# Deformable convolution, per-image attention and a top-two mixture of experts

A Trainium2 kernel in raw Bass, and a series of changes to it. Each change is traced through the code, then its result is given.

The kernel runs in two stages: `conv_stage` computes a deformable convolution over eight images, and `token_stage` runs attention, a gate and the chosen experts on the resulting tokens. In `token_stage` the images go in four couples: the tensor engine projects, scores and ranks into four PSUM tensors of two banks each, the scalar engine takes exponentials and copies, and the vector engine does reductions and gate choices. The Pool queue then scatters every token twice into `rows` in DRAM, 32 indirect DMAs in all. The sync engine loads expert tiles back into a ring of 12 buffers, and a loop of `STEPS` steps transposes each tile, multiplies it by expert weights and sends the products to `parts`. The same PSUM banks serve attention first and the expert steps later, and counting semaphores order every hand-over between engines.

## The inputs

The reference program's inputs, by name, type and shape:

~~~text
x: float32 [8, 16, 16, 64]
L0_conv_dw_w: float32 [3, 3, 1, 64]
L0_conv_dw_b: float32 [64]
L0_conv_om_w: float32 [64, 216]
L0_conv_om_b: float32 [216]
L0_conv_vp_w: float32 [64, 64]
L0_conv_vp_b: float32 [64]
L0_conv_op_w: float32 [64, 64]
L1_attn_Wq: float32 [64, 64]
L1_attn_bq: float32 [64]
L1_attn_Wk: float32 [64, 64]
L1_attn_bk: float32 [64]
L1_attn_Wv: float32 [64, 64]
L1_attn_bv: float32 [64]
L1_ffn_gate_w: float32 [64, 16]
L1_ffn_gate_b: float32 [16]
L1_ffn_w1: float32 [16, 64, 128]
L1_ffn_w2: float32 [16, 64, 128]
L1_ffn_w3: float32 [16, 128, 64]
~~~

## The kernel

This version passes the check below. Parts that the changes do not touch are left out, as marked.

~~~python
from contextlib import ExitStack
import concourse.bass as bass
from concourse import mybir
F32 = mybir.dt.float32
F32R = mybir.dt.float32r
BF16 = mybir.dt.bfloat16
I32 = mybir.dt.int32
U32 = mybir.dt.uint32
ALU = mybir.AluOpType
ACT = mybir.ActivationFunctionType
AX_X = mybir.AxisListType.X
P = 128
IMAGES, H, W, C = 8, 16, 16, 64
PIX = H * W
TT = IMAGES * PIX // P
TPI = PIX // P
GROUPS = 8
GC = C // GROUPS
TAPS = 9
OFFSETS = 2 * TAPS
OMJ = 3 * TAPS
DUO = 2
DUOS = GROUPS // DUO
QUADS = 4
SLABS = IMAGES // 2
SELS = 9
ROWS = 120
BANK = 512
PAIRS = (TAPS + 1) // 2
BATCHES = TAPS
WPI = 2 * BATCHES
TRING, PROD, LAG = 3, 4, 1
EXPERTS, HIDDEN = 16, 128
SCALE = float(C) ** -0.5
GN_EPS, LN_EPS = 1e-5, 1e-5
COUPLES = IMAGES // 2
CAP = IMAGES * PIX
DEAD = EXPERTS * CAP
ROW = C + 2
STEPS = (2 * CAP - EXPERTS) // P + EXPERTS
BLANK = 16 * ROW
BLANKS = 9
def positive(value):
    return not isinstance(value, int) or value > 0
def count(eng, value):
    return value if isinstance(value, int) else eng.snap(value)
def spread(ap, dim, n):
    ap = ap.unsqueeze(dim)
    return ap.broadcast_to([n if k == dim else size for k, size in enumerate(ap.shape)])
KEEP = {"pair": P, "fold": 2 * 32, "rows": DUO, "vp_w": 2 * C, "vp_bias": 2 * DUO * GC, "op_w": C, "dw": TAPS,
        "dw_bias": 1, "om_b": QUADS, "kernel_at": QUADS}
START = {"om_w": QUADS * P, "sel": SELS * P, "grid": QUADS * PIX}
KEEP_COLS, START_COLS = sum(KEEP.values()), sum(START.values())
def columns(pack):
    ends, end = [], 0
    for width in pack.values():
        ends.append(slice(end, end + width))
        end += width
    return ends
def conv_stage(nc, d, t_tok, pack, pack_in, slots, blank_in):
    with ExitStack() as ctx:
        def sb(name, shape, dt=F32, where=ctx):
            return where.enter_context(nc.sbuf_tensor(name, shape, dt))
        def sem(name):
            return ctx.enter_context(nc.semaphore(name))
# ... lines 66 to 110 left out
        ps_t = [ctx.enter_context(nc.psum_tensor(f"ps_t{i}", [P, 2, BANK], F32)) for i in range(TRING)]
        ps_d = ctx.enter_context(nc.psum_tensor("ps_d", [P, BANK], F32))
        ps_m = ctx.enter_context(nc.psum_tensor("ps_m", [P, BANK], F32))
# ... lines 114 to 152 left out
        Y, X, M = 0, 1, 2
        REPS = [(Y, 0), (M, 0), (Y, 1), (M, 1), (X, 0), (Y, 2), (M, 2), (Y, 3), (M, 3), (Y, 4), (M, 4),
                (X, 1), (X, 2), (X, 3)]
        JOBS = [("om", 0), ("om", 1), ("v", 0)] + [("rep", r) for r in range(len(REPS))]
        JOBS.insert(2 * LAG + 1, ("out", 0))
        RESIDUAL_AT = 2 * LAG + 1
        TAPS_AT = (4, 5, 7, 8, 10, 11, 13, 14, 16)
        XV_AT = 6
        FIRST = [(Y, 0), (M, 0), (X, 0), (Y, 1), (M, 1), (X, 1), (Y, 2),
                 (M, 2), (X, 2), (Y, 3), (M, 3), (X, 3), (M, 4), (Y, 4)]
        BY_ACT = [job for job in FIRST if job[0] == Y or job == (X, 3)]
        BY_DVE = [job for job in FIRST if job not in BY_ACT]
        TURNED = 2
        FIRST_B = PAIRS - TURNED
        def first_bank(r):
            return ps_m[:, :] if r % 7 == 6 else ps_t[r % 7 // 2][:, r % 7 % 2, :]
        def outs(n, r):
            return len(REPS) * n + r - len(BY_DVE)
        def pair_taps(k):
            return slice(2 * k, min(2 * k + 2, TAPS))
        def product(w, par):
            return prod[(WPI * par + w) % PROD]
        block = ctx.enter_context(nc.Block())
        @block.sync
        def _(sp):
            sp.dma_start(x_turned[:, :, :, :].rearrange("p s y x -> p (s y x)"), d["x_turned"]).then_inc(x_in, 16)
            sp.dma_start(keep[:, :], d["keep"]).then_inc(keep_in, 16)
            sp.dma_start(start[:, :], d["start"]).then_inc(start_in, 16)
            sp.dma_start(t_tok[:, :, :], xview).then_inc(tokens_in, 16)
            sp.dma_start(pack[:, :], d["attention"]).then_inc(pack_in, 16)
            def blank_slots(first, last):
                view = slots[0:DEAD, :].rearrange("(p r) c -> p (r c)", p=P).rearrange("p (j a b) -> p j a b", a=2, b=BLANK)
                for j in range(first, last):
                    sp.dma_start(view[:, j, :, :], spread(blank[:, :], 1, 2)).then_inc(blank_in, 16)
            def fill(n, par):
                used = count(sp, WPI * (n - 1))
                if positive(used):
                    sp.wait_ge(weighted, used)
                for k in range(PAIRS):
                    sp.wait_ge(a_done, PAIRS * n + k + 1)
                    for m in range(DUOS):
                        src = a[32 * m:32 * m + 32, pair_taps(k), :]
                        sp.dma_start(a_rep[par][:, m, pair_taps(k), :],
                                     src.unsqueeze(1).broadcast_to([32, 4, src.shape[1], PIX]))\
                          .then_inc(a_filled[k][m // 2], 16)
            sp.wait_ge(blanked, 1)
            blank_slots(0, 3)
            fill(0, 0)
            blank_slots(3, 5)
            fill(1, 1)
            blank_slots(5, 8)
            sp.dma_start(slots[DEAD:DEAD + P, :], blank[:, 0:ROW]).then_inc(blank_in, 16)
            with sp.Fori(1, IMAGES // 2) as it:
                for par in range(2):
                    fill(2 * it + par, par)
# ... lines 208 to 237 left out
            def output(i, free_sem, free):
                pe.wait_ge(d_copied, i + 1)
                pe.wait_ge(free_sem, free)
                for t in range(TPI):
                    for h in range(2):
                        mm = pe.matmul(ps_m[:, t * C:(t + 1) * C],
                                       d_sb[:, h * PIX + t * P:h * PIX + (t + 1) * P], op_w,
                                       start=h == 0, stop=h == 1)
                mm.then_inc(out_ps, 1)
# ... lines 247 to 271 left out
            def replicate(r, n, free_sem, free):
                kind, k = REPS[r]
                pe.wait_ge(free_sem, free)
                if r in (0, 5):
                    pe.wait_ge(om_low, 2 * n + (1 if r == 0 else 2))
                spread_out(kind, k, ps_m[:, :])
            def emptied(t):
                for r in (7 + 2 * t, 8 + 2 * t):
                    if FIRST[r] in BY_ACT:
                        pe.wait_ge(rep_out, BY_ACT.index(FIRST[r]) + 1)
                    else:
                        pe.wait_ge(first_out, BY_DVE.index(FIRST[r]) + 1)
# ... lines 284 to 329 left out
            def freed(s, n):
                kind, r = JOBS[s]
                if kind == "om":
                    return om_copied, 2 * n + r + 1
                return rep_out, outs(n, r + 1)
# ... lines 335 to 396 left out
            def values_in(s):
                act.wait_ge(xn_ready, s + 1)
                if positive(s):
                    act.wait_ge(v_ps, s)
                act.activation(xv[:, :, :, :], spread(inner(s), 2, DUO), ACT.Copy).then_inc(xv_ready, 1)
# ... lines 402 to 410 left out
            def high_offsets(half, n):
                act.wait_ge(om_copied, 2 * n + half + 1)
                if positive(len(REPS) * n):
                    act.wait_ge(rep_ps, len(REPS) * n)
                act.activation(om_r[0:ROWS, 2 * half:2 * half + 2, :], om_f[0:ROWS, 2 * half:2 * half + 2, :],
                               ACT.Copy).then_inc(om_high, 1)
# ... lines 417 to 438 left out
            def hat(r, n, par):
                kind, k = REPS[r]
                act.wait_ge(rep_out, outs(n, r + 1))
                for dst, done in ((a, a_hat), (b[par], b_done))[kind:(2 if k == PAIRS - 1 else kind + 1)]:
                    v = dst[:, pair_taps(k), :]
                    act.activation(v, v, ACT.Relu, bias=1.0, scale=-1.0).then_inc(done, 1)
            def copy_d(i):
                act.wait_ge(reduced, BATCHES * (i + 1))
                if positive(i):
                    act.wait_ge(out_ps, i)
                act.activation(d_sb[:, :], ps_d[:, :], ACT.Copy).then_inc(d_copied, 1)
# ... lines 450 to 603 left out
            def first_abs(k):
                dve.wait_ge(rep_ps, FIRST.index((X, k)) + 1)
                dve.tensor_scalar(b[0][:, pair_taps(k), :].rearrange("p t x -> p (t x)").bitcast(I32),
                                  first_bank(FIRST.index((X, k))).bitcast(I32), 0x7FFFFFFF, None, ALU.bitwise_and)\
                   .then_inc(first_out, 1)
            def first_turn(k):
                dve.wait_ge(first_out, BY_DVE.index((X, k)) + 1)
                v = b[0][:, pair_taps(k), :]
                dve.tensor_scalar(v, v, 1.0, 1.0, ALU.min, ALU.subtract).then_inc(first_hat, 1)
# ... lines 613 to 627 left out
        def _(pool):
            pool.memset(minus_half[:, :], -0.5).then_inc(zeroed, 1)
            pool.memset(xpad[:, :, :, :], 0.0).then_inc(zeroed, 1)
            pool.memset(blank[:, :], 1.0).then_inc(blanked, 1)
            pool.wait_ge(zeroed, 2)
            pool.wait_ge(gn_steps, 5)
            pool.tensor_tensor(grstd[:, :], gvar_eps[:, :], minus_half[:, :], ALU.pow).then_inc(gn_pow, 1)
            def low_offsets(half, n):
                if half == 0 and positive(n):
                    pool.wait_ge(a_done, PAIRS * n)
                pool.wait_ge(om_high, 2 * n + half + 1)
                q = slice(2 * half, 2 * half + 2)
                pool.tensor_tensor(om_r[64:ROWS, q, :], om_f[64:ROWS, q, :], om_r[64:ROWS, q, :].bitcast(F32),
                                   ALU.subtract).then_inc(om_low, 1)
            def tables(n, par, slab):
                pool.wait_ge(keep_in, 16)
                pool.wait_ge(om_low, 2 * n + 2)
                pool.wait_ge(v_done, slab + 1)
                if positive(WPI * (n - 1)):
                    pool.wait_ge(sampled, WPI * (n - 1))
                for j in range(DUO):
                    op = pool.tensor_tensor(vt[par][:, :, j, :, :].rearrange("p h y c -> p y h c"),
                                            v_sb[:, :, par, j, :].rearrange("p y (h c) -> p y h c", h=2),
                                            spread(spread(spread(rows[:, j], 1, H), 2, 2), 3, 4), ALU.mult)
                op.then_inc(vt_ready, 1)
            def masked(k, n, par):
                pool.wait_ge(a_hat, PAIRS * n + k + 1)
                if isinstance(n, int) and n == 0:
                    pool.wait_ge(first_out, BY_DVE.index((M, k)) + 1)
                v = a[:, pair_taps(k), :]
                wide = 2 if k < PAIRS - 1 else 1
                pool.tensor_tensor(v, v, mask[(PAIRS * par + k) % 2][:, 0:wide, :], ALU.mult).then_inc(a_done, 1)
            def image(n, par, slab):
                low_offsets(0, n)
                low_offsets(1, n)
                tables(n, par, slab)
                for k in range(PAIRS):
                    masked(k, n, par)
            image(0, 0, 0)
            image(1, 1, 0)
            image(2, 0, 1)
            with pool.Fori(1, IMAGES // 2 - 1) as it:
                image(2 * it + 1, 1, it)
                image(2 * it + 2, 0, it + 1)
            image(IMAGES - 1, 1, SLABS - 1)
ATTENTION = {"q_w": P, "k_w": P, "v_w": P, "v_bias": P, "gate_w": 2 * EXPERTS, "gate_bias": EXPERTS, "ident": P,
             "ones": P, "before": P, "q_bias": 1, "k_bias": 1, "expert_row": EXPERTS, "expert_at": EXPERTS,
             "step_at": 1, "step_row": 1}
ATTENTION_COLS = sum(ATTENTION.values())
def token_stage(nc, d, out, t_tok, pack, pack_in, rows, parts, blank_in):
    K = 2 * TPI
    RING, WRING = 12, 6
    LOADS = 4
    CHUNKS = 2 * COUPLES
    HALF = K // 2
    LN_STEPS = 2 * K + 1
    GATE_STEPS = 2 * K + 3
    with ExitStack() as ctx:
        def sb(name, shape, dt=F32):
            return ctx.enter_context(nc.sbuf_tensor(name, shape, dt))
        def ps(name):
            return ctx.enter_context(nc.psum_tensor(name, [P, 2, BANK], F32))
        def sem(name):
            return ctx.enter_context(nc.semaphore(name))
        two = range(2)
        at = {n: pack[:, cols] for n, cols in zip(ATTENTION, columns(ATTENTION))}
        ident, ones, q_bias, k_bias = at["ident"], at["ones"], at["q_bias"], at["k_bias"]
        minus_half = sb("minus_half2", [P, K])
        stats = [sb(f"ln_stats{s}", [P, K, 6]) for s in two]
        moments = [sb(f"ln_moments{s}", [P, COUPLES, K, 2]) for s in two]
        var_eps = [sb(f"ln_var{s}", [P, COUPLES, K]) for s in two]
        rstd = [sb(f"ln_rstd{s}", [P, COUPLES, K]) for s in two]
        normed = [sb(f"ln_out{s}", [P, TPI, 2, C]) for s in two]
        xt = [sb(f"xt{s}", [P, TPI * P]) for s in two]
        q_s = sb("q_s", [P, PIX])
        k_s = sb("k_s", [P, PIX])
        v_sb = [sb(f"v_tok{b}", [P, TPI, 2, C + 1]) for b in two]
        top = sb("score_max", [P, K])
        ntop = sb("score_nmax", [P, K])
        prob = sb("prob", [P, 2, TPI, PIX])
        prob_t = sb("prob_t", [P, 2, TPI, PIX])
        rsum = sb("prob_rsum", [P, K])
        logit = sb("logit", [P, K, EXPERTS])
        top8 = sb("top8", [P, K, 8])
        idx8 = sb("idx8", [P, K, 8], U32)
        gap = sb("gap", [P, K])
        gap_exp = sb("gap_exp", [P, K])
# ... lines 715 to 717 left out
        hots = sb("hots", [P, K, EXPERTS])
        tally = sb("tally", [P, COUPLES, EXPERTS])
        pick = sb("pick", [P, K, 2, EXPERTS])
        slot_f = sb("slot_f", [P, K, 2])
        slot_at = sb("slot_at", [P, TT, 2], I32)
        stage = sb("stage", [P, TT, 2, ROW])
        full = sb("full", [P, EXPERTS], I32)
        tiles = sb("tiles", [P, EXPERTS], I32)
        flat = sb("flat", [P, EXPERTS])
        ends = sb("ends", [P, EXPERTS])
        skip = sb("skip", [P, EXPERTS])
        past = sb("past", [P, EXPERTS])
        skipped = sb("skipped", [P, EXPERTS])
        sums = sb("sums", [P, 2])
        cols = sb("cols", [P, 2])
        table = sb("table", [2, P], I32)
        x_in = [sb(f"x_in{b}", [P, C + ROW]) for b in range(RING)]
        w_in = [sb(f"w_in{b}", [P, HIDDEN + C]) for b in range(WRING)]
        xs = [sb(f"xs{b}", [P, P]) for b in two]
        gated = [sb(f"gated{b}", [P, P]) for b in two]
        hidden = [sb(f"hidden{b}", [P, P]) for b in two]
        y_sb = [sb(f"y_sb{b}", [P, C]) for b in range(RING)]
        both = [sb(f"both{b}", [P, HALF, 2, C]) for b in range(CHUNKS)]
        added = [sb(f"added{b}", [P, HALF, C]) for b in range(CHUNKS)]
        bank_xv, bank_s, bank_p, bank_go = ps("ps_xv"), ps("ps_s"), ps("ps_p"), ps("ps_go")
        ps_x = [bank_xv[:, 0, 0:PIX], bank_go[:, 0, 0:PIX]]
        ps_qk = bank_xv[:, 0, :].rearrange("p (w x) -> p w x", w=2)
        ps_v = bank_xv[:, 1, 0:2 * P]
        ps_c = bank_xv[:, 1, 0:EXPERTS]
        ps_tab = bank_xv[0:2, 1, P:2 * P]
        ps_s = bank_s[:, :, :].rearrange("p i (t x) -> p i t x", t=TPI)
        ps_p = bank_p[:, :, :].rearrange("p i (k x) -> p i k x", k=TPI)
        ps_g = bank_go[:, 0, 0:K * EXPERTS]
        ps_r = bank_go[:, 0, K * EXPERTS:2 * K * EXPERTS]
        ps_o = bank_go[:, 1, 0:K * (C + 1)].rearrange("p (k c) -> p k c", k=K)
        ps_xt = [bank_xv[:, b, 0:P] for b in two]
        ps_h1 = [bank_s[:, b, 0:P] for b in two]
        ps_h2 = [bank_p[:, b, 0:P] for b in two]
        ps_y = [bank_go[:, b, 0:C] for b in two]
        cleared = sem("cleared2")
        ln_stat = [sem(f"ln_stat{s}") for s in two]
        ln_pow = [sem(f"ln_pow{s}") for s in two]
        ln_done = [sem(f"ln_done{s}") for s in two]
        x_ps = [sem(f"x_ps{s}") for s in two]
        x_done = [sem(f"x_done{s}") for s in two]
        qk_ps = sem("qk_ps")
        v_ps = sem("v_ps2")
        q_done = sem("q_done")
        k_done = sem("k_done")
        v_done = sem("v_done2")
        s_ps = sem("s_ps")
        max_step = sem("max_step")
        exp_done = sem("exp_done")
        p_ps = sem("p_ps")
        p_done = sem("p_done")
        o_ps = sem("o_ps")
        rsum_done = sem("rsum_done")
        res_done = sem("res_done")
        g_ps = sem("g_ps")
        g_step = sem("g_step")
        gap_done = sem("gap_done")
        gap_expd = sem("gap_expd")
        hots_done = sem("hots_done")
        tallied = sem("tallied")
        r_ps = sem("r_ps")
        pick_step = sem("pick_step")
        slot_step = sem("slot_step")
        slot_done = sem("slot_done")
        share_step = sem("share_step")
        share_done = sem("share_done")
        staged = sem("staged")
        placed = sem("placed")
        c_ps = sem("c_ps")
        tab_step = sem("tab_step")
        cols_done = sem("cols_done")
        tab_ps = sem("tab_ps")
        tab_done = sem("tab_done")
        x_here = [sem(f"x_here{b}") for b in range(RING)]
        w_here = [sem(f"w_here{b}") for b in range(WRING)]
        sent = [sem(f"sent{b}") for b in range(RING)]
        xt_ps = sem("xt_ps")
        xs_done = sem("xs_done")
        h_ps = sem("h_ps")
        silu_done = sem("silu_done")
        hidden_done = sem("hidden_done")
        y_ps = sem("y_ps")
        y_done = sem("y_done")
        both_in = [sem(f"both_in{b}") for b in range(CHUNKS)]
        sum_done = sem("sum_done")
        finished = sem("finished")
        stored = sem("stored")
        out_view = out.rearrange("n h w c -> (n h w) c").rearrange("(t p) c -> p t c", p=P)
        parts_view = parts.rearrange("(t p w) c -> p t w c", p=P, w=2)
        w_rows = d["experts"]
        def table_values(eng, line, s, most):
            ahead = min(LOADS, STEPS - s)
            return nc.values_load_multi_w_load_instructions(
                table[line:line + 1, s:s + ahead], engines=(eng.engine,), min_val=0, max_val=most,
                skip_runtime_bounds_check_because="the table's entries are clamped where they are made")[1]
        def uses(s):
            return s // RING + 1
        block = ctx.enter_context(nc.Block())
        @block.sync
        def _(sp):
            sp.wait_ge(tab_done, 1)
            sp.wait_ge(placed, 16 * 2 * TT)
            for s in range(STEPS):
                b = s % RING
                if s % LOADS == 0:
                    at_rows = table_values(sp, 0, s, DEAD)
                row = at_rows[s % LOADS]
                if positive(s - RING + 1):
                    sp.wait_ge(sent[b], 16 * (uses(s) - 1))
                sp.dma_start(x_in[b][:, 0:C], rows[bass.ds(row, P), 0:C]).then_inc(x_here[b], 16)
                sp.dma_start(x_in[b][:, C:C + ROW], rows[bass.ds(row, P), :]).then_inc(x_here[b], 16)
            for b in range(RING):
                sp.wait_ge(sent[b], 16 * ((STEPS - 1 - b) // RING + 1))
            for c in range(0, CHUNKS, 2):
                sp.dma_start(both[c][:, :, :, :], parts_view[:, HALF * c:HALF * (c + 1), :, :]).then_inc(both_in[c], 16)
            for c in range(0, CHUNKS, 2):
                sp.wait_ge(finished, c + 1)
                sp.dma_start(out_view[:, HALF * c:HALF * (c + 1), :], t_tok[:, HALF * c:HALF * (c + 1), :])\
                  .then_inc(stored, 16)
            sp.wait_ge(stored, 16 * CHUNKS)
        @block.vector
        def _(dve):
            def ln_stats(s, q):
                if s:
                    dve.wait_ge(res_done, q + 1)
                for k in range(K):
                    dve.bn_stats(stats[s][:, k, :], t_tok[:, K * q + k, :]).then_inc(ln_stat[s], 1)
            def ln_moments(s, q):
                dve.wait_ge(ln_stat[s], LN_STEPS * q + K)
                for k in range(K):
                    dve.bn_aggr(moments[s][:, q, k, :], stats[s][:, k, :]).then_inc(ln_stat[s], 1)
            def ln_variance(s, q):
                dve.wait_ge(ln_stat[s], LN_STEPS * q + 2 * K)
                dve.tensor_scalar(var_eps[s][:, q, :], moments[s][:, q, :, 1], LN_EPS, None, ALU.add)\
                   .then_inc(ln_stat[s], 1)
# ... lines 857 to 867 left out
            def score_max(q):
                dve.wait_ge(s_ps, q + 1)
                dve.tensor_reduce(top[:, :], bank_s[:, :, :].rearrange("p i (t x) -> p (i t) x", t=TPI), AX_X, ALU.max)\
                   .then_inc(max_step, 1)
            def score_negate(q):
                dve.wait_ge(max_step, 2 * q + 1)
                if positive(q):
                    dve.wait_ge(exp_done, K * q)
                dve.tensor_scalar(ntop[:, :], top[:, :], -SCALE, None, ALU.mult).then_inc(max_step, 1)
            def invert_sums(q):
                dve.wait_ge(o_ps, q + 1)
                dve.reciprocal(rsum[:, :], ps_o[:, :, C]).then_inc(rsum_done, 1)
# ... lines 880 to 886 left out
            def gate_logits(q):
                dve.wait_ge(g_ps, q + 1)
                dve.tensor_tensor(logit[:, :, :].rearrange("p (i t) e -> p i t e", i=2),
                                  ps_g.rearrange("p (t i e) -> p i t e", t=TPI, i=2),
                                  spread(spread(at["gate_bias"], 1, TPI), 1, 2), ALU.add).then_inc(g_step, 1)
            def top_largest(q):
                dve.wait_ge(g_step, GATE_STEPS * q + 1)
                for k in range(K):
                    dve.max(top8[:, k, :], logit[:, k, :]).then_inc(g_step, 1)
# ... lines 896 to 932 left out
            def step_table():
# ... lines 934 to 939 left out
                dve.wait_ge(tab_step, 3)
                dve.tensor_tensor_scan(out=ends[:, :], data0=ones[:, 0:EXPERTS], data1=flat[:, :], initial=0.0,
                                       op0=ALU.mult, op1=ALU.add).then_inc(tab_step, 1)
                dve.tensor_scalar(skip[:, :], flat[:, :], -float(P), float(CAP), ALU.mult, ALU.add).then_inc(tab_step, 1)
# ... lines 944 to 957 left out
            def keep_x(s):
                dve.wait_ge(xt_ps, s + 1)
                if positive(s - 1):
                    dve.wait_ge(h_ps, s - 1)
                dve.tensor_copy(xs[s % 2][:, :], ps_xt[s % 2]).then_inc(xs_done, 1)
            def hide(s):
                dve.wait_ge(silu_done, s + 1)
                if positive(s - 1):
                    dve.wait_ge(y_ps, s - 1)
                dve.tensor_tensor(hidden[s % 2][:, :], ps_h2[s % 2], gated[s % 2][:, :], ALU.mult).then_inc(hidden_done, 1)
            def finish(q):
                dve.wait_ge(both_in[q], 16)
# ... lines 970 to 973 left out
            def ln(s, q):
                ln_stats(s, q)
                ln_moments(s, q)
                ln_variance(s, q)
            def largest(q):
                score_max(q)
                score_negate(q)
            def residual(q):
                invert_sums(q)
                add_values(q)
            def choose(q):
                gate_logits(q)
                top_largest(q)
                top_index(q)
                top_hot(q)
            def place(q):
                top_slot(q)
                top_share(q)
# ... lines 992 to 1024 left out
            step_table()
            keep_x(0)
            keep_x(1)
            hide(0)
            for s in range(STEPS):
                if s + 2 < STEPS:
                    keep_x(s + 2)
                if s + 1 < STEPS:
                    hide(s + 1)
            for c in range(CHUNKS):
                finish(c)
        @block.gpsimd
        def _(pool):
            pool.memset(minus_half[:, :], -0.5).then_inc(cleared, 1)
            for b in two:
                pool.memset(v_sb[b][:, :, :, C:C + 1], 1.0).then_inc(cleared, 1)
            pool.iota(stage[:, :, :, C + 1:C + 2].bitcast(I32), [[2 * P, TT], [1, 2]], base=0, channel_multiplier=2)\
                .then_inc(cleared, 1)
            pool.wait_ge(cleared, 4)
            def power(s, q):
                pool.wait_ge(ln_stat[s], LN_STEPS * (q + 1))
                pool.tensor_tensor(rstd[s][:, q, :], var_eps[s][:, q, :], minus_half[:, :], ALU.pow)\
                    .then_inc(ln_pow[s], 1)
            def place(q, half):
                pool.wait_ge(staged, 2 * (q + 1))
                pool.wait_ge(blank_in, 16 * BLANKS)
                pool.wait_ge(slot_done, q + 1)
                pool.wait_ge(share_done, q + 1)
                for k in range(K * q + HALF * half, K * q + HALF * (half + 1)):
                    for w in two:
                        pool.indirect_dma_start(
                            out=rows[:, :], out_offset=bass.IndirectOffsetOnAxis(ap=slot_at[:, k, w:w + 1], axis=0),
                            in_=stage[:, k, w, :], in_offset=None)\
                            .then_inc(placed, 16)
            def send(s):
                b = s % RING
                pool.wait_ge(y_done, s + 1)
                pool.indirect_dma_start(
                    out=parts[:, :],
                    out_offset=bass.IndirectOffsetOnAxis(ap=x_in[b][:, C + ROW - 1:C + ROW].bitcast(I32), axis=0),
                    in_=y_sb[b][:, :], in_offset=None, bounds_check=last_part, oob_is_err=False)\
                    .then_inc(sent[b], 16)
            for q in range(COUPLES):
                power(0, q)
            power(1, 0)
            power(1, 1)
            place(0, 0)
            power(1, 2)
            place(0, 1)
            place(1, 0)
            power(1, 3)
            place(1, 1)
            for q in (2, 3):
                for half in two:
                    place(q, half)
            last_part = pool.snap(2 * TT * P - 1)
            for s in range(STEPS):
                send(s)
        @block.scalar
        def _(act):
            act.wait_ge(pack_in, 16)
            def turned(s, q):
                act.wait_ge(x_ps[s], q + 1)
                if positive(q):
                    act.wait_ge(g_ps if s else v_ps, q)
                act.activation(xt[s][:, :], ps_x[s], ACT.Copy).then_inc(x_done[s], 1)
            def copy_qk(q):
# ... lines 1092 to 1103 left out
            def exps(q, i):
                act.wait_ge(max_step, 2 * q + 2)
                if positive(q):
                    act.wait_ge(p_ps, 2 * q)
                for t in range(TPI):
                    k = TPI * i + t
                    act.activation(prob[:, i, t, :], ps_s[:, i, t, :], ACT.Exp, bias=ntop[:, k:k + 1], scale=SCALE)\
                       .then_inc(exp_done, 1)
            def copy_p(q, i):
                act.wait_ge(p_ps, 2 * q + i + 1)
                if positive(q):
                    act.wait_ge(o_ps, q)
                act.activation(prob_t[:, i, :, :], ps_p[:, i, :, :], ACT.Copy).then_inc(p_done, 1)
            def keep(q):
                act.wait_ge(ln_done[1], q + 1)
                for i in two:
                    k = K * q + TPI * i
                    act.activation(stage[:, k:k + TPI, :, 0:C], spread(normed[1][:, :, i, :], 2, 2), ACT.Copy)\
                       .then_inc(staged, 1)
            def gap_exps(q):
                act.wait_ge(gap_done, q + 1)
                if positive(q):
                    act.wait_ge(share_done, q)
                act.activation(gap_exp[:, :], gap[:, :], ACT.Exp).then_inc(gap_expd, 1)
# ... lines 1128 to 1137 left out
            def silu(s):
                act.wait_ge(h_ps, s + 1)
                if positive(s - 1):
                    act.wait_ge(hidden_done, s - 1)
                act.activation(gated[s % 2][:, :], ps_h1[s % 2], ACT.Silu).then_inc(silu_done, 1)
            def shared(s):
# ... lines 1144 to 1149 left out
            def weights(q):
                exps(q, 0)
                exps(q, 1)
            def turned_weights(q):
                copy_p(q, 0)
                copy_p(q, 1)
# ... lines 1156 to 1205 left out
        def _(pe):
            pe.wait_ge(pack_in, 16)
            def turn(s, q):
                pe.wait_ge(ln_done[s], q + 1)
                if positive(q):
                    pe.wait_ge(pick_step if s else k_done, q)
                for t in range(TPI):
                    mm = pe.transpose(ps_x[s][:, t * P:(t + 1) * P],
                                      normed[s][:, t, :, :].rearrange("p i c -> p (i c)"), ident)
                mm.then_inc(x_ps[s], 1)
            def project_qk(q):
                pe.wait_ge(x_done[0], q + 1)
                for c, n in enumerate(("q_w", "k_w")):
                    mm = pe.matmul(ps_qk[:, c, :], at[n], xt[0][:, :], start=True, stop=True)
                mm.then_inc(qk_ps, 1)
            def project_v(q):
                if positive(q):
                    pe.wait_ge(v_done, q)
                for t in range(TPI):
                    pe.matmul(ps_v[:, t * P:(t + 1) * P], xt[0][:, t * P:(t + 1) * P], at["v_w"], start=True, stop=False)
                    mm = pe.matmul(ps_v[:, t * P:(t + 1) * P], ones, at["v_bias"], start=False, stop=True)
                mm.then_inc(v_ps, 1)
            def scores(q):
                pe.wait_ge(q_done, q + 1)
                pe.wait_ge(k_done, q + 1)
                if positive(q):
                    pe.wait_ge(exp_done, K * q)
                for t in range(TPI):
                    for i in two:
                        h = slice(64 * i, 64 * i + 64)
                        mm = pe.matmul(ps_s[:, i, t, :], q_s[h, t * P:(t + 1) * P], k_s[h, :], start=True, stop=True)
                mm.then_inc(s_ps, 1)
            def turn_p(q):
                for i in two:
                    pe.wait_ge(exp_done, K * q + TPI * (i + 1))
                    if positive(2 * (q - 1) + i + 1):
                        pe.wait_ge(p_done, 2 * (q - 1) + i + 1)
                    for t in range(TPI):
                        for k in range(TPI):
                            mm = pe.transpose(ps_p[:, i, k, t * P:(t + 1) * P], prob[:, i, t, k * P:(k + 1) * P], ident)
                    mm.then_inc(p_ps, 1)
            def values(q):
                pe.wait_ge(v_done, q + 1)
                if positive(q):
                    pe.wait_ge(res_done, q)
                for i in two:
                    pe.wait_ge(p_done, 2 * q + i + 1)
                    for t in range(TPI):
                        for k in range(TPI):
                            mm = pe.matmul(ps_o[:, TPI * i + t, :], prob_t[:, i, k, t * P:(t + 1) * P],
                                           v_sb[q % 2][:, k, i, :], start=k == 0, stop=k == TPI - 1)
                mm.then_inc(o_ps, 1)
            def gate_product(q):
                pe.wait_ge(x_done[1], q + 1)
                for t in range(TPI):
                    mm = pe.matmul(ps_g[:, 2 * EXPERTS * t:2 * EXPERTS * (t + 1)], xt[1][:, t * P:(t + 1) * P],
                                   at["gate_w"], start=True, stop=True)
                mm.then_inc(g_ps, 1)
            def rank(q):
                pe.wait_ge(hots_done, q + 1)
                pe.matmul(ps_r, at["before"], hots[:, :, :].rearrange("p k e -> p (k e)"), start=True, stop=False)
                for k in range(K - 1):
                    pe.matmul(ps_r[:, EXPERTS * (k + 1):], ones, spread(hots[:, k, :], 1, K - 1 - k),
                              start=False, stop=False)
                if positive(q):
                    pe.wait_ge(tallied, q)
                for c in range(q):
                    pe.matmul(ps_r, ones, spread(tally[:, c, :], 1, K), start=False, stop=False)
                pe.matmul(ps_r, ones, spread(at["expert_row"], 1, K), start=False, stop=True).then_inc(r_ps, 1)
            def counts():
                pe.wait_ge(tallied, COUPLES)
                pe.wait_ge(v_done, COUPLES)
                for c in range(COUPLES):
                    mm = pe.matmul(ps_c, ones, tally[:, c, :], start=c == 0, stop=c == COUPLES - 1)
                mm.then_inc(c_ps, 1)
                pe.wait_ge(cols_done, 2)
                pe.matmul(ps_tab, cols[:, :], ident, start=True, stop=True).then_inc(tab_ps, 1)
            def turn_in(s):
                b = s % RING
                pe.wait_ge(x_here[b], 32 * uses(s))
                if positive(s - 1):
                    pe.wait_ge(xs_done, s - 1)
                pe.transpose(ps_xt[s % 2], x_in[b][:, 0:2 * C], ident).then_inc(xt_ps, 1)
            def products(s):
                b = s % WRING
                pe.wait_ge(xs_done, s + 1)
                pe.wait_ge(w_here[b], 16 * (s // WRING + 1))
                if positive(s - 1):
                    pe.wait_ge(hidden_done, s - 1)
                pe.matmul(ps_h1[s % 2], w_in[b][0:C, 0:HIDDEN], xs[s % 2][0:C, :], start=True, stop=True)
                pe.matmul(ps_h2[s % 2], w_in[b][C:P, 0:HIDDEN], xs[s % 2][C:P, :], start=True, stop=True)\
                  .then_inc(h_ps, 1)
            def output(s):
                b = s % WRING
                pe.wait_ge(hidden_done, s + 1)
                if positive(s - 1):
                    pe.wait_ge(y_done, s - 1)
                pe.matmul(ps_y[s % 2], hidden[s % 2][:, :], w_in[b][:, HIDDEN:HIDDEN + C], start=True, stop=True)\
                  .then_inc(y_ps, 1)
            turn(0, 0)
            project_qk(0)
            project_v(0)
            scores(0)
            turn(0, 1)
            project_qk(1)
            turn_p(0)
            values(0)
            scores(1)
            project_v(1)
            turn(0, 2)
            project_qk(2)
            turn(1, 0)
            project_v(2)
            turn_p(1)
            gate_product(0)
            values(1)
            scores(2)
            rank(0)
            turn(0, 3)
            project_qk(3)
            project_v(3)
            turn(1, 1)
            turn_p(2)
            gate_product(1)
            values(2)
            scores(3)
            rank(1)
            turn(1, 2)
            turn_p(3)
            gate_product(2)
            values(3)
            rank(2)
            turn(1, 3)
            gate_product(3)
            rank(3)
            counts()
            turn_in(0)
            turn_in(1)
            products(0)
            for s in range(STEPS):
                if s + 2 < STEPS:
                    turn_in(s + 2)
                if s + 1 < STEPS:
                    products(s + 1)
                output(s)
def shape_arrays(np):
    ident = np.eye(P, dtype=np.float32)
    pair = np.zeros((P, P), np.float32)
    for r in range(P):
        pair[r, r] = pair[r, r ^ 1] = 0.5
    fold = np.zeros((P, 2, 32), np.float32)
    for r in range(P):
        for h in range(2):
            fold[r, h, GC * h + 4 * (r // 64) + r % 4] = 1.0
    rows = (np.arange(P)[:, None] // 16 % DUO == np.arange(DUO)).astype(np.float32)
    sel = np.zeros((P, SELS, P), np.float32)
    at = np.arange(P)
    for which in range(SELS):
        for part in (0, 64):
            sel[part + 8 * min(which, 6) + at // 16, which, at] = 1.0
        if which in (0, 1, 6):
            sel[ROWS, which], sel[ROWS + 1, which] = -(at % 16), 1.0
        if which in (2, 3, 7):
            sel[ROWS, which], sel[ROWS + 2, which] = -(at % 16), 1.0
    grid = np.zeros((P, QUADS, H, W), np.float32)
    grid[ROWS] = 1.0
    grid[ROWS + 1] = np.arange(H)[:, None]
    grid[ROWS + 2] = np.arange(W)[None, :]
    kernel_at = np.zeros((P, QUADS), np.float32)
    for q in range(QUADS):
        for r, (tap, kind) in enumerate(places(q)):
            step = (tap % 3 - 1, tap // 3 - 1, 0)[kind]
            for part in (0, 64):
                kernel_at[part + 8 * r:part + 8 * r + 8, q] = step
    first = np.zeros((P, 1), np.float32)
    first[0] = 1.0
    expert_at = np.arange(EXPERTS, dtype=np.float32)[None, :]
    step_at = at.astype(np.float32).reshape(P, 1)
    return {"ident": ident, "pair": pair, "ones": np.ones((P, P), np.float32),
            "before": (at[:, None] < at[None, :]).astype(np.float32), "expert_row": first * expert_at * CAP,
            "expert_at": np.repeat(expert_at, P, 0), "step_at": step_at, "step_row": step_at * P,
            "fold": fold.reshape(P, -1), "rows": rows, "sel": sel.reshape(P, -1),
            "grid": grid.reshape(P, -1), "kernel_at": kernel_at}
def places(q):
    y, x, m = 1, 0, 2
    rows = [(2 * q, y), (2 * q + 1, y), (2 * q, x), (2 * q + 1, x), (2 * q, m), (2 * q + 1, m)]
    return rows + ([(TAPS - 1, (y, x, m)[q])] if q < 3 else [])
def laid_out(inputs, np):
# ... lines 1394 to 1409 left out
    vp_bias = np.repeat(np.tile(f["L0_conv_vp_b"].reshape(DUOS, DUO * GC), (1, 2)), 32, 0)
# ... lines 1411 to 1414 left out
    def couple(m):
        both = np.zeros((2, C, 2, m.shape[1]), m.dtype)
        both[0, :, 0] = both[1, :, 1] = m
        return both.reshape(P, -1)
# ... lines 1419 to 1431 left out
def packed(arrays, np):
    packs = {"keep": KEEP, "start": START, "attention": ATTENTION}
    members = {name for pack in packs.values() for name in pack}
    side = {p: np.ascontiguousarray(np.concatenate([arrays[n] for n in pack], 1)) for p, pack in packs.items()}
    return {**{n: a for n, a in arrays.items() if n not in members}, **side}
def program(nc, d, out):
    rows = nc.dram_tensor("rows", (DEAD + P, ROW), F32).ap()
    parts = nc.dram_tensor("parts", (2 * TT * P, C), F32).ap()
    with ExitStack() as ctx:
        t_tok = ctx.enter_context(nc.sbuf_tensor("t_tok", [P, TT, C], F32))
        pack = ctx.enter_context(nc.sbuf_tensor("attention_pack", [P, ATTENTION_COLS], F32))
        pack_in = ctx.enter_context(nc.semaphore("pack_in"))
        blank_in = ctx.enter_context(nc.semaphore("blank_in"))
        conv_stage(nc, d, t_tok, pack, pack_in, rows, blank_in)
        token_stage(nc, d, out, t_tok, pack, pack_in, rows, parts, blank_in)
def kernel(**inputs):
# ... lines 1448 to 1452 left out
    d = {name: nc.dram_tensor(f"in_{name}", a.shape, mybir.dt.from_np(a.dtype), kind="ExternalInput").ap()
         for name, a in arrays.items()}
    out = nc.dram_tensor("out", (IMAGES, H, W, C), F32, kind="ExternalOutput").ap()
# ... lines 1456 to 1459 left out
~~~

## The check

Each version is built for the chip and then run in the instruction-level simulator with its race detector on. The run must end, and the outputs must be finite and agree with the reference within bounds. A version can fail by a data race (a PSUM bank conflict among them), a semaphore race, a deadlock, NaN or inf, wrong values, a read of memory that it has not written, or a refusal by the build. The simulator fills memory that was never written with NaN and refuses most reads of bytes that still belong to an earlier tile.

## Change 1, to the kernel above

~~~diff
--- before.py
+++ after.py
@@ -678,6 +678,8 @@
     K = 2 * TPI
     RING, WRING = 12, 6
     LOADS = 4
+    STEP_BUSY = 128
+    BUSY, BUSY_FROM = 6, 26
     CHUNKS = 2 * COUPLES
     HALF = K // 2
     LN_STEPS = 2 * K + 1
@@ -1280,6 +1282,12 @@
                 mm.then_inc(c_ps, 1)
                 pe.wait_ge(cols_done, 2)
                 pe.matmul(ps_tab, cols[:, :], ident, start=True, stop=True).then_inc(tab_ps, 1)
+            def keep_busy():
+                pe.wait_ge(exp_done, K * COUPLES)
+                pe.wait_ge(placed, 16 * BUSY_FROM)
+                for _ in range(BUSY):
+                    pe.matmul(bank_s[:, 0, :], ident, prob[:, 0, :, :].rearrange("p t x -> p (t x)"),
+                              start=True, stop=True)
             def turn_in(s):
                 b = s % RING
                 pe.wait_ge(x_here[b], 32 * uses(s))
@@ -1339,6 +1347,7 @@
             gate_product(3)
             rank(3)
             counts()
+            keep_busy()
             turn_in(0)
             turn_in(1)
             products(0)
@@ -1347,6 +1356,7 @@
                     turn_in(s + 2)
                 if s + 1 < STEPS:
                     products(s + 1)
+                    pe.matmul(bank_xv[:, 0, P:P + STEP_BUSY], ident, prob[:, 0, 0, 0:STEP_BUSY], start=True, stop=True)
                 output(s)
 def shape_arrays(np):
     ident = np.eye(P, dtype=np.float32)
~~~

The change adds `keep_busy`, which waits until `placed` reaches `16 * BUSY_FROM` and then issues `BUSY` matmuls into `bank_s`, and a matmul into `bank_xv` after each `products(s + 1)`. Two things are to be checked: whether `placed` at that count identifies which scatters have landed, and whether no engine reads `bank_xv[:, 0, :]` while the per-step matmul writes it.

`place` issues 4 scatters per call and is called 8 times, so `placed` rises by 16 for each of 32 scatters, to 512. The waits inside `place` are on `staged`, `blank_in`, `slot_done` and `share_done`, so scatters of several calls can be in flight together. `pe.wait_ge(placed, 16 * BUSY_FROM)` asks for 416, the worth of 26. The Trainium skill's page "DMA: Bandwidth & Descriptors" states that a DMA's 16 increments come from engines that finish independently. The first 26 scatters make 416, and so do the last 26 while the first six are open. The count names no set of scatters, which is a semaphore race. On a chip this wait alone would harm nothing, because the matmuls behind it read `ident` and `prob`, not `rows`.

`ps_xt[0]` lies in `bank_xv[:, 0, :]`. At `s` = 0 `turn_in(2)` releases `keep_x(2)` to read it, while `products(1)` waits for `xs_done` 2, not 3, so the copy can overlap the per-step matmul. This second fault comes later: `keep_busy()` stands ahead of the step loop in the tensor queue.

Verdict: it fails with a semaphore race.

Result: the version failed with a semaphore race.

~~~text
SemaphoreRace: PE (I-5633) waits for semaphore $185 placed >= 416, which can be met by Pool (I-4276) (incremented it to 16), Pool (I-4279) (incremented it to 32), Pool (I-4282) (incremented it to 48), Pool (I-4285) (incremented it to 64), Pool (I-4294) (incremented it to 80), Pool (I-4297) (incremented it to 96), Pool (I-4300) (incremented it to 112), Pool (I-4303) (incremented it to 128), Pool (I-4310) (incremented it to 144), Pool (I-4313) (incremented it to 160), Pool (I-4316) (incremented it to 176), Pool (I-4319) (incremented it to 192), Pool (I-4328) (incremented it to 208), Pool (I-4331) (incremented it to 224), Pool (I-4334) (incremented it to 240), Pool (I-4337) (incremented it to 256), Pool (I-4344) (incremented it to 272), Pool (I-4347) (incremented it to 288), Pool (I-4350) (incremented it to 304), Pool (I-4353) (incremented it to 320), Pool (I-4360) (incremented it to 336), Pool (I-4363) (incremented it to 352), Pool (I-4366) (incremented it to 368), Pool (I-4369) (incremented it to 384), Pool (I-4376) (incremented it to 400), Pool (I-4379) (incremented it to 416) and also by Pool (I-4300) (incremented it to 112), Pool (I-4303) (incremented it to 128), Pool (I-4310) (incremented it to 144), Pool (I-4313) (incremented it to 160), Pool (I-4316) (incremented it to 176), [cut]
~~~

## Change 2, to the kernel above

~~~diff
--- before.py
+++ after.py
@@ -678,6 +678,8 @@
     K = 2 * TPI
     RING, WRING = 12, 6
     LOADS = 4
+    STEP_BUSY = 128
+    BUSY, BUSY_FROM = 6, 26
     CHUNKS = 2 * COUPLES
     HALF = K // 2
     LN_STEPS = 2 * K + 1
@@ -787,6 +789,7 @@
         share_done = sem("share_done")
         staged = sem("staged")
         placed = sem("placed")
+        placed_last = sem("placed_last")
         c_ps = sem("c_ps")
         tab_step = sem("tab_step")
         cols_done = sem("cols_done")
@@ -820,7 +823,8 @@
         @block.sync
         def _(sp):
             sp.wait_ge(tab_done, 1)
-            sp.wait_ge(placed, 16 * 2 * TT)
+            sp.wait_ge(placed, 16 * BUSY_FROM)
+            sp.wait_ge(placed_last, 16 * (2 * TT - BUSY_FROM))
             for s in range(STEPS):
                 b = s % RING
                 if s % LOADS == 0:
@@ -1055,7 +1059,7 @@
                         pool.indirect_dma_start(
                             out=rows[:, :], out_offset=bass.IndirectOffsetOnAxis(ap=slot_at[:, k, w:w + 1], axis=0),
                             in_=stage[:, k, w, :], in_offset=None)\
-                            .then_inc(placed, 16)
+                            .then_inc(placed if 2 * k + w < BUSY_FROM else placed_last, 16)
             def send(s):
                 b = s % RING
                 pool.wait_ge(y_done, s + 1)
@@ -1280,6 +1284,12 @@
                 mm.then_inc(c_ps, 1)
                 pe.wait_ge(cols_done, 2)
                 pe.matmul(ps_tab, cols[:, :], ident, start=True, stop=True).then_inc(tab_ps, 1)
+            def keep_busy():
+                pe.wait_ge(exp_done, K * COUPLES)
+                pe.wait_ge(placed, 16 * BUSY_FROM)
+                for _ in range(BUSY):
+                    pe.matmul(bank_s[:, 0, :], ident, prob[:, 0, :, :].rearrange("p t x -> p (t x)"),
+                              start=True, stop=True)
             def turn_in(s):
                 b = s % RING
                 pe.wait_ge(x_here[b], 32 * uses(s))
@@ -1339,6 +1349,7 @@
             gate_product(3)
             rank(3)
             counts()
+            keep_busy()
             turn_in(0)
             turn_in(1)
             products(0)
@@ -1347,6 +1358,7 @@
                     turn_in(s + 2)
                 if s + 1 < STEPS:
                     products(s + 1)
+                    pe.matmul(bank_xv[:, 0, P:P + STEP_BUSY], ident, prob[:, 0, 0, 0:STEP_BUSY], start=True, stop=True)
                 output(s)
 def shape_arrays(np):
     ident = np.eye(P, dtype=np.float32)
~~~

The change counts the scatters on `placed` and `placed_last`, adds `keep_busy` matmuls behind `placed`, and adds a matmul into `bank_xv` after each `products(s + 1)`. Two things are to be checked: whether the per-step matmul never writes `bank_xv[:, 0, :]` while `keep_x` reads `ps_xt`, and whether exactly `BUSY_FROM` scatters increment `placed` and all others `placed_last`.

`bank_xv[:, 0, :]` is 512 fp32 per partition, one 2 KiB bank. `ps_xt[0]` takes its columns 0 to 127, and the per-step matmul writes columns 128 to 255 on all 128 partitions. At `s` = 0 the tensor queue holds `turn_in(2)`, which fills `ps_xt[0]` and raises `xt_ps` to 3, then `products(1)`, then the new matmul. `keep_x(2)` reads `ps_xt[0]` once `xt_ps` is 3 and `h_ps` is 1, a count that `products(0)` already gave.

Ahead of the matmul, `products(1)` waits for `xs_done` 2, which covers `keep_x(0)` and `keep_x(1)`. `xs_done` 3, the end of `keep_x(2)`, is not awaited there. The copy and the write can therefore run together. The Trainium skill's page "PSUM — Partial Sum Buffer" states that two engines on one bank and quadrant collide even at disjoint columns, so this is a data race.

For the scatters, `2 * k + w` runs from 0 to 31: 26 increment `placed`, giving 416, and 6 increment `placed_last`, giving 96. Both waits name full totals, so that place holds.

Verdict: it fails with a data race.

Result: the version failed with a data race.

~~~text
PsumBankConflict: PSUM bank conflict (core 0): DVE READ(ps_xv) and the earlier PE WRITE(ps_xv) both use PSUM bank 0, partitions 0-31, and nothing orders them: the earlier instruction is PE instruction #1351 and engine DVE is only synchronized with PE instructions through #1348. Two engines may not access one 2048-byte PSUM bank within the same 32-partition quadrant at the same time, reads included and whether or not their bytes overlap (here partitions 0-127 on PE and 0-127 on DVE): the bank is one single-ported RAM per partition and the hardware does not arbitrate. On trn2 the NEFF runs to completion and NRT reports TRAINIUM_NC_ERROR_TYPE_PSUM_COLLISION (NRT_EXEC_COMPLETED_WITH_ERR, code 1004), a colliding read can return corrupted data and a colliding Activation or DVE write is mostly dropped; measured for every pairing of a PE write, an Activation read or write and a DVE read or write in one block, clean across quadrants and across banks. Order the two with a semaphore wait, or put them on different banks. (neuron-cc's scheduler fences such pairs, in a pass concourse does not run; Tile serializes the accesses to each PSUM bank.)
[cut]
~~~

## Change 3, to the kernel above

~~~diff
--- before.py
+++ after.py
@@ -678,6 +678,7 @@
     K = 2 * TPI
     RING, WRING = 12, 6
     LOADS = 4
+    BUSY, BUSY_FROM = 6, 26
     CHUNKS = 2 * COUPLES
     HALF = K // 2
     LN_STEPS = 2 * K + 1
@@ -787,6 +788,7 @@
         share_done = sem("share_done")
         staged = sem("staged")
         placed = sem("placed")
+        placed_last = sem("placed_last")
         c_ps = sem("c_ps")
         tab_step = sem("tab_step")
         cols_done = sem("cols_done")
@@ -820,7 +822,8 @@
         @block.sync
         def _(sp):
             sp.wait_ge(tab_done, 1)
-            sp.wait_ge(placed, 16 * 2 * TT)
+            sp.wait_ge(placed, 16 * BUSY_FROM)
+            sp.wait_ge(placed_last, 16 * (2 * TT - BUSY_FROM))
             for s in range(STEPS):
                 b = s % RING
                 if s % LOADS == 0:
@@ -1055,7 +1058,7 @@
                         pool.indirect_dma_start(
                             out=rows[:, :], out_offset=bass.IndirectOffsetOnAxis(ap=slot_at[:, k, w:w + 1], axis=0),
                             in_=stage[:, k, w, :], in_offset=None)\
-                            .then_inc(placed, 16)
+                            .then_inc(placed if 2 * k + w < BUSY_FROM else placed_last, 16)
             def send(s):
                 b = s % RING
                 pool.wait_ge(y_done, s + 1)
@@ -1280,6 +1283,12 @@
                 mm.then_inc(c_ps, 1)
                 pe.wait_ge(cols_done, 2)
                 pe.matmul(ps_tab, cols[:, :], ident, start=True, stop=True).then_inc(tab_ps, 1)
+            def keep_busy():
+                pe.wait_ge(exp_done, K * COUPLES)
+                pe.wait_ge(placed, 16 * BUSY_FROM)
+                for _ in range(BUSY):
+                    pe.matmul(bank_s[:, 0, :], ident, prob[:, 0, :, :].rearrange("p t x -> p (t x)"),
+                              start=True, stop=True)
             def turn_in(s):
                 b = s % RING
                 pe.wait_ge(x_here[b], 32 * uses(s))
@@ -1339,6 +1348,7 @@
             gate_product(3)
             rank(3)
             counts()
+            keep_busy()
             turn_in(0)
             turn_in(1)
             products(0)
~~~

The change counts the first `BUSY_FROM` scatters on `placed` and the rest on `placed_last`, and adds `keep_busy`, which issues `BUSY` matmuls into `bank_s` after `counts`. Two things are to be checked: whether each wait on `placed` and `placed_last` equals the full total that semaphore receives, and whether every read of `ps_s` has ended before `keep_busy` writes `bank_s[:, 0, :]`.

`2 * k + w` takes each value from 0 to 31 once, since `TT` is 16. Values 0 to 25 increment `placed`, 26 × 16 = 416, and values 26 to 31 increment `placed_last`, 6 × 16 = 96. The sync engine waits for 416 and 96, and `keep_busy` waits for 416. Each wait is the whole total of its semaphore, so it is met only when all scatters counted there have landed, and the loads from `rows` still follow all 32.

`ps_s` is `bank_s`. `score_max` reads it and `exps` reads it. Each couple adds four to `exp_done`, so `K * COUPLES` = 16 means that every `exps` activation has ended. `exps(3, i)` waits for `max_step` 8, which follows `score_max(3)`. All these reads precede the write, and `prob[:, 0, :, :]` is final.

Afterwards `products(0)` writes `ps_h1[0]` in the same bank. The Trainium skill's page "TensorE: Matmul & The Clock Gate" states that matmuls complete in program order, so `silu(0)`, released by `h_ps`, reads only after the `BUSY` matmuls.

Verdict: it passes the check.

Result: the version passed the check.

## Change 4, on top of change 3

~~~diff
--- before.py
+++ after.py
@@ -755,6 +755,7 @@
         ps_h1 = [bank_s[:, b, 0:P] for b in two]
         ps_h2 = [bank_p[:, b, 0:P] for b in two]
         ps_y = [bank_go[:, b, 0:C] for b in two]
+        ps_go_spare = [bank_go[:, b, 2 * P:3 * P] for b in two]
         cleared = sem("cleared2")
         ln_stat = [sem(f"ln_stat{s}") for s in two]
         ln_pow = [sem(f"ln_pow{s}") for s in two]
@@ -1306,9 +1307,10 @@
                   .then_inc(h_ps, 1)
             def output(s):
                 b = s % WRING
-                pe.wait_ge(hidden_done, s + 1)
                 if positive(s - 1):
                     pe.wait_ge(y_done, s - 1)
+                pe.matmul(ps_go_spare[s % 2], ident, ones, start=True, stop=True)
+                pe.wait_ge(hidden_done, s + 1)
                 pe.matmul(ps_y[s % 2], hidden[s % 2][:, :], w_in[b][:, HIDDEN:HIDDEN + C], start=True, stop=True)\
                   .then_inc(y_ps, 1)
             turn(0, 0)
@@ -1348,7 +1350,6 @@
             gate_product(3)
             rank(3)
             counts()
-            keep_busy()
             turn_in(0)
             turn_in(1)
             products(0)
~~~

The change drops the call of `keep_busy`, and adds to `output` a matmul into `ps_go_spare` between its waits on `y_done` and `hidden_done`. Two things are to be checked: whether all reads of `ps_o` and `ps_y` in the same half of `bank_go` precede that matmul, and whether `products` writes `bank_s` only after its last reads without the `exp_done` wait in `keep_busy`.

`ps_o` lies in half 1, which the new matmul first writes in `output(1)`. `values(q)` waits for `res_done` `q` before it overwrites `ps_o`, so `res_done` 4 marks the last couple as read. `ln_stats(1, 3)` waits for that count, and `power(1, 3)` waits for `ln_stat[1]` at 9 × 4 = 36. On Pool it stands ahead of `place(1, 1)` through `place(3, 1)`, whose scatters are needed for the 416 and 96 that the sync engine awaits before it loads `x_in`. `turn_in(0)` waits for that load, so every `ps_o` read is over. For `ps_y[s % 2]`, `pe.wait_ge(y_done, s - 1)` still precedes the matmul and covers step `s - 2`; steps 0 and 1 have no earlier `ps_y` reader. Half 0, first written in `output(0)`, held `ps_x[1]`, `ps_g` and `ps_r`: `gate_product(3)` waited for `x_done[1]` 4, and `products(1)` waits for `xs_done` 2, which `keep_x(1)` gives behind all the gate work in the vector queue.

`products(0)` writes `ps_h1[0]` in `bank_s`, which `score_max` and `exps` read. `turn_p(3)`, earlier in the tensor queue, waits at `i` = 1 for `exp_done` 12 + 4 = 16, the total of four couples with four activations each. Each `exps(3, i)` had waited for `max_step` 8, after `score_max(3)`. The bank is free without the call.

Verdict: it passes the check.

Result: the version passed the check.

## Change 5, to the kernel above

~~~diff
--- before.py
+++ after.py
@@ -678,6 +678,8 @@
     K = 2 * TPI
     RING, WRING = 12, 6
     LOADS = 4
+    STEP_BUSY = 128
+    BUSY, BUSY_FROM = 6, 26
     CHUNKS = 2 * COUPLES
     HALF = K // 2
     LN_STEPS = 2 * K + 1
@@ -1280,6 +1282,12 @@
                 mm.then_inc(c_ps, 1)
                 pe.wait_ge(cols_done, 2)
                 pe.matmul(ps_tab, cols[:, :], ident, start=True, stop=True).then_inc(tab_ps, 1)
+            def keep_busy():
+                pe.wait_ge(exp_done, K * COUPLES)
+                pe.wait_ge(placed, 16 * BUSY_FROM)
+                for _ in range(BUSY):
+                    pe.matmul(bank_s[:, 0, :], ident, prob[:, 0, :, :].rearrange("p t x -> p (t x)"),
+                              start=True, stop=True)
             def turn_in(s):
                 b = s % RING
                 pe.wait_ge(x_here[b], 32 * uses(s))
@@ -1347,6 +1355,7 @@
                     turn_in(s + 2)
                 if s + 1 < STEPS:
                     products(s + 1)
+                    pe.matmul(bank_xv[:, 0, P:P + STEP_BUSY], ident, prob[:, 0, 0, 0:STEP_BUSY], start=True, stop=True)
                 output(s)
 def shape_arrays(np):
     ident = np.eye(P, dtype=np.float32)
~~~

The change defines `keep_busy` without calling it, and adds a matmul from `prob` into `bank_xv[:, 0, P:P + STEP_BUSY]` after each `products(s + 1)`. Two things are to be checked: whether `prob[:, 0, 0, :]` is written and final by then through waits already in the tensor queue, and whether `keep_x` is never reading `ps_xt` from `bank_xv[:, 0, :]` during that matmul.

`prob[:, 0, 0, :]` is written by `exps(q, 0)`, last for `q` = 3. Each couple adds four to `exp_done`, 16 in all. `turn_p(3)` waits for 14 and then for 16, and it stands in the tensor queue ahead of the step loop. The operand of the new matmul is written and final, so this place holds.

`ps_xt[0]` is `bank_xv[:, 0, 0:P]`, and the new matmul writes columns 128 to 255 of that same 2 KiB bank, on all partitions. At `s` = 0 the tensor queue runs `turn_in(2)` into `ps_xt[0]`, `products(1)`, then this matmul. `turn_in(2)` brings `xt_ps` to 3 and `products(0)` had brought `h_ps` to 1, which are the two counts that `keep_x(2)` needs to start reading.

`products(1)` waits for `xs_done` 2, so only `keep_x(0)` and `keep_x(1)` are known to have ended. `keep_x(2)` raises `xs_done` to 3, and the tensor queue issues the matmul without that count. The vector read and the tensor write meet in one bank unordered; disjoint columns do not help, and this is a data race.

Verdict: it fails with a data race.

Result: the version failed with a data race.

~~~text
PsumBankConflict: PSUM bank conflict (core 0): DVE READ(ps_xv) and the earlier PE WRITE(ps_xv) both use PSUM bank 0, partitions 0-31, and nothing orders them: the earlier instruction is PE instruction #1345 and engine DVE is only synchronized with PE instructions through #1342. Two engines may not access one 2048-byte PSUM bank within the same 32-partition quadrant at the same time, reads included and whether or not their bytes overlap (here partitions 0-127 on PE and 0-127 on DVE): the bank is one single-ported RAM per partition and the hardware does not arbitrate. On trn2 the NEFF runs to completion and NRT reports TRAINIUM_NC_ERROR_TYPE_PSUM_COLLISION (NRT_EXEC_COMPLETED_WITH_ERR, code 1004), a colliding read can return corrupted data and a colliding Activation or DVE write is mostly dropped; measured for every pairing of a PE write, an Activation read or write and a DVE read or write in one block, clean across quadrants and across banks. Order the two with a semaphore wait, or put them on different banks. (neuron-cc's scheduler fences such pairs, in a pass concourse does not run; Tile serializes the accesses to each PSUM bank.)
[cut]
~~~
